# A change to a kernel

A Trainium2 kernel in raw Bass. Each change is traced through the code before it is run; then its result is given, and at the end why.

## The inputs

The reference program's inputs, by name, type and shape:

~~~text
x: float32 [8, 256, 256]
cond_8: float32 [8, 8]
L0_cond_skill_gate: float32 [8, 256, 1024]
L0_cond_skill_up: float32 [8, 256, 1024]
L0_cond_skill_down: float32 [8, 1024, 256]
L0_cond_shared_gate: float32 [256, 1024]
L0_cond_shared_up: float32 [256, 1024]
L0_cond_shared_down: float32 [1024, 256]
L0_attn_in_proj_weight: float32 [768, 256]
L0_attn_in_proj_bias: float32 [768]
L0_attn_out_w: float32 [256, 256]
L0_attn_out_b: float32 [256]
L0_cond2_W_base: float32 [256, 256]
L0_cond2_b_base: float32 [256]
L0_cond2_As: float32 [8, 16, 256]
L0_cond2_Bs: float32 [8, 256, 16]
L0_ffn_Ws1: float32 [256, 1024]
L0_ffn_bs1: float32 [1024]
L0_ffn_Ws2: float32 [512, 256]
L0_ffn_bs2: float32 [256]
L0_ffn_We1: float32 [12, 256, 1536]
L0_ffn_be1: float32 [12, 1536]
L0_ffn_We2: float32 [12, 768, 256]
L0_ffn_be2: float32 [12, 256]
L0_ffn_Wr: float32 [256, 12]
L0_ffn_br: float32 [12]
~~~

## The kernel

This version passes the check below. Parts that the changes do not touch are left out, as marked.

~~~python
from contextlib import ExitStack
import numpy as np
import concourse.bass as bass
from concourse import mybir
F32 = mybir.dt.float32
F32R = mybir.dt.float32r
I32 = mybir.dt.int32
U32 = mybir.dt.uint32
ALU = mybir.AluOpType
ACT = mybir.ActivationFunctionType
AX_X = mybir.AxisListType.X
ds = bass.ds
P = 128
B, S, D = 8, 256, 256
T = B * S
C = D // P
TT = T // P
COND_E, COND_I, COND_K = 8, 1024, 2
PAIR = 2 * P
# ... lines 20 to 22 left out
COND_PAIRS = COND_I // PAIR
# ... lines 24 to 27 left out
SGP = S // SG
GRP = 16
NG = SGP // GRP
SGT = SGP * B
LR = 16
LORA_SCALE = 2.0
E, HS, HR = 12, 512, 768
TAU = 1.5
ES = 256
# ... lines 37 to 39 left out
BLK = 512
NB = T // BLK
C_ID, C_MASK, C_HEADS = 0, P, 2 * P
# ... lines 43 to 52 left out
S_W, S_ROW, S_N = D, D + 1, D + 2
V_BQ, V_BK, V_OB, V_BB, V_BA, V_BG, V_W = 0, 2, 4, 6, 8, 12, 16
R_BV, R_BS2, R_BR, R_W = 0, D, 2 * D, 2 * D + E
W_QKV, W_O, W_B, W_A, W_L, W_W = 0, 1536, 2048, 2560, 2816, 3072
class Chip:
    def __init__(self, ins, out):
        self.xT = ins["xT"]
# ... lines 60 to 71 left out
def stage_cond(nc, k):
    with ExitStack() as ctx:
# ... lines 74 to 77 left out
        def sem(name):
            return ctx.enter_context(nc.semaphore("a_" + name))
        RING = 4
        NQ = 2 * MLPS * COND_PAIRS
        BQ = NQ // 2
        XP = COND_PAIRS * COND_K
# ... lines 84 to 101 left out
        w_hi = sb("w_hi", [P, RING + COND_PAIRS, CHUNK], F32R)
        w_lo = sb("w_lo", [P, RING + COND_PAIRS, CHUNK], F32R)
        x_raw = [sb(f"x_raw{i}", [P, C, S]) for i in range(2)]
        x_hi = [sb(f"x_hi{i}", [P, C, S], F32R) for i in range(2)]
        x_lo = [sb(f"x_lo{i}", [P, C, S], F32R) for i in range(2)]
        g_act = [sb(f"g_act{i}", [P, 2 * S]) for i in range(2)]
        hid = [sb(f"hid{i}", [P, 2 * S]) for i in range(2)]
        h_hi = [sb(f"h_hi{i}", [P, 2 * S], F32R) for i in range(2)]
        h_lo = [sb(f"h_lo{i}", [P, 2 * S], F32R) for i in range(2)]
        ps_g = [ps(f"ps_g{i}", [P, 2 * S]) for i in range(2)]
        ps_u = [ps(f"ps_u{i}", [P, 2 * S]) for i in range(2)]
        ps_d = [ps(f"ps_d{i}", [P, C, S]) for i in range(2)]
# ... lines 114 to 118 left out
        rows_in = sem("rows_in")
        w_bc = sem("w_bc")
        w_col_ok = sem("w_col_ok")
        raw_in = [sem(f"raw_in{i}") for i in range(RING)]
        x_in = [sem(f"x_in{i}") for i in range(2)]
        w_hi_ok = sem("w_hi_ok")
        w_lo_ok = sem("w_lo_ok")
        x_hi_ok = sem("x_hi_ok")
        x_lo_ok = sem("x_lo_ok")
        gu_ok = sem("gu_ok")
        gelu_ok = sem("gelu_ok")
        hid_ok = sem("hid_ok")
        h_hi_ok = sem("h_hi_ok")
        h_lo_ok = sem("h_lo_ok")
        down_ok = sem("down_ok")
        c_ok = sem("c_ok")
        par_in = sem("par_in")
        empty = sem("empty")
        x_out = sem("x_out")
        ident1 = sb("ident1", [1, P])
        U = ES // P
        slots = sb("slots", [P, U, S_N])
        block = ctx.enter_context(nc.Block())
        @block.sync
# ... lines 143 to 158 stand in the diff
                    at = half * XP + n
                    sp.wait_ge(w_lo_ok, it * (6 * XP) + 3 * (at + 1))
                    sp.dma_start(w_raw[n % RING][:, :], k.cond_w[ds(e, 1), n % COND_PAIRS].rearrange("e p n -> (e p) n")
                                 ).then_inc(raw_in[n % RING], 16)
            def next_x(b, half):
                sp.wait_ge(x_lo_ok, b - 1)
                sp.dma_start(x_raw[half][:, :, :], k.xT[:, :, ds(b * S, S)]).then_inc(x_in[half], 16)
            with sp.Fori(0, STEPS - 1) as it:
                for half in range(2):
                    expert = [sp.value_load(i_row[0:1, ds(it * 4 + half * 2 + j, 1)], min_val=0, max_val=COND_E - 1)
                              for j in range(COND_K)]
                    batch(it, half)
                    next_x(it * 2 + half + 2, half)
            for half in range(2):
                b = 2 * (STEPS - 1) + half
                expert = [sp.value_load(i_row[0:1, 2 * b + j:2 * b + j + 1], min_val=0, max_val=COND_E - 1)
                          for j in range(COND_K)]
                batch(STEPS - 1, half)
            sp.wait_ge(par_in, 64)
        @block.gpsimd
        def _(pool):
            pool.wait_ge(route, 12)
            pool.dma_start(w_row[0:1, :].rearrange("o (b m) -> o b m", b=B), wk3[:, :]).then_inc(rows_in, 16)
            pool.dma_start(i_row[0:1, :].rearrange("o (b m) -> o b m", b=B), top_i[:, 0:COND_K]).then_inc(rows_in, 16)
# ... lines 183 to 185 left out
            pool.tensor_copy(slots[:, :, S_ROW:S_N].bitcast(U32), k.head_sb[:, C_PAD:C_HEAD].unsqueeze(2)
                             ).then_inc(empty, 1)
            pool.wait_ge(empty, 2)
            x_v = k.x_slots.rearrange("(t u p) d -> p t u d", u=U, p=P)
# ... lines 190 to 192 left out
            pool.dma_start(k.out[T:T + ES, :].rearrange("(u p) d -> p u d", p=P), slots[:, :, 0:D]).then_inc(x_out, 16)
            pool.wait_ge(x_out, 16 * NT + 16)
        @block.scalar
        def _(act):
# ... lines 197 to 199 left out
            def weight_heads(slot, raw, landed):
                act.wait_ge(raw_in[raw], landed)
                for i in range(3):
                    act.activation(w_hi[:, slot, i * PIECE:(i + 1) * PIECE],
                                   w_raw[raw][:, i * PIECE:(i + 1) * PIECE], ACT.Copy).then_inc(w_hi_ok, 1)
            def x_heads(half, landed):
                act.wait_ge(x_in[half], landed)
                act.activation(x_hi[half][:, :, :], x_raw[half][:, :, :], ACT.Copy).then_inc(x_hi_ok, 1)
            weight_heads(RING, 0, 16)
            x_heads(0, 16)
            for m in range(1, COND_PAIRS):
                weight_heads(RING + m, m, 16)
            def step(it, last):
                for q in range(NQ):
# ... lines 214 to 218 left out
                    act.activation(h_hi[q % 2][:, :], hid[q % 2][:, :], ACT.Copy).then_inc(h_hi_ok, 1)
# ... lines 220 to 230 left out
        def _(dve):
# ... lines 232 to 236 left out
            dve.sem_inc(hid_ok, 2)
            dve.sem_inc(c_ok, 2)
# ... lines 239 to 258 left out
            def x_tails(half, b):
                dve.wait_ge(x_hi_ok, b + 1)
                dve.tensor_tensor(x_lo[half][:, :, :], x_raw[half][:, :, :], x_hi[half][:, :, :].bitcast(F32),
# ... lines 262 to 264 left out
            for m in range(1, COND_PAIRS):
# ... lines 266 to 269 left out
            def step(it, last):
                for q in range(NQ):
                    half, ql = divmod(q, BQ)
                    m = ql // COND_PAIRS
# ... lines 274 to 282 left out
                    if 0 <= n < XP:
                        weight_tails(n % RING, n % RING, it * (6 * XP) + 3 * (COND_PAIRS + half * XP + n))
# ... lines 285 to 295 left out
        def _(pe):
            pe.sem_inc(down_ok, 2)
            def gate_up(it, q):
# ... lines 299 to 301 left out
                if ql >= COND_PAIRS:
                    n = ql - COND_PAIRS
                    slot = n % RING
                    pe.wait_ge(w_lo_ok, it * (6 * XP) + 3 * (COND_PAIRS + half * XP + n + 1))
# ... lines 306 to 309 left out
                for dst, off in ((ps_g[q % 2], 0), (ps_u[q % 2], PIECE)):
                    for i in range(2):
                        for c in range(C):
                            cols = slice(off + c * PAIR + i * P, off + c * PAIR + (i + 1) * P)
                            wh, wl = w_hi[:, slot, cols], w_lo[:, slot, cols]
                            o = dst[:, i * S:(i + 1) * S]
# ... lines 316 to 319 left out
            def down(it, q):
                half, ql = divmod(q, BQ)
                slot = (ql - COND_PAIRS) % RING if ql >= COND_PAIRS else RING + ql
# ... lines 323 to 325 left out
                for d in range(C):
                    for i in range(2):
                        cols = slice(2 * PIECE + i * D + d * P, 2 * PIECE + i * D + (d + 1) * P)
                        wh, wl = w_hi[:, slot, cols], w_lo[:, slot, cols]
                        hh, hl = h_hi[q % 2][:, i * S:(i + 1) * S], h_lo[q % 2][:, i * S:(i + 1) * S]
# ... lines 331 to 337 left out
            pe.wait_ge(rows_in, 32)
# ... lines 339 to 347 left out
def span(start, n):
    return slice(start, start + n) if isinstance(start, int) else ds(start, n)
# ... lines 350 to 353 left out
def stage_attention(nc, k):
    with ExitStack() as ctx:
# ... lines 356 to 359 left out
        def sem(name):
            return ctx.enter_context(nc.semaphore("b_" + name))
        ROWS = 32
        NJ = P // ROWS
        NS = NG * NJ
# ... lines 365 to 374 left out
        x_raw = sb("x_raw", [P, C, B, SGP])
        qq = sb("qq", [P, C, SGT])
        qm = [sb(f"qm{i}", [P, C, 2, P]) for i in range(2)]
# ... lines 378 to 397 left out
        x_in = sem("x_in")
# ... lines 399 to 402 left out
        qm_ok = [sem(f"qm{o}_ok") for o in range(2)]
# ... lines 404 to 429 left out
        def _(sp):
            sp.dma_start(sh_raw[:, :], k.shared_w[0]).then_inc(sh_in, 16)
            sp.dma_start(k.cst[:, :], k.consts).then_inc(cst_in, 16)
            x_v = k.xT.rearrange("p c (b s) -> p c b s", b=B)
            with sp.Fori(0, SG) as it:
                sp.wait_ge(x2_ok, it * 2 + 2)
                for c in range(C):
                    sp.dma_start(x_raw[:, c, :, :], x_v[:, c, :, ds(it * SGP, SGP)]).then_inc(x_in, 16)
# ... lines 438 to 442 left out
        def block_of(it, c):
            return grouped(k.c_sb[:, :, c, span(it * SGP, SGP)])
# ... lines 445 to 455 left out
        def _(pool):
            pool.sem_inc(sm_lo_ok, 2)
            pool.sem_inc(alo_ok, 2)
# ... lines 459 to 475 left out
                                   ).then_inc(alo_ok, 1)
            def step(it, last):
                for n in range(NS):
                    pool.wait_ge(sm_hi_ok, it * NS + n + 1)
                    pool.tensor_tensor(sm_lo[n % 4][:, :, :], sm[n % 2][:, :, :], sm_hi[n % 4][:, :, :].bitcast(F32),
                                       ALU.subtract).then_inc(sm_lo_ok, 1)
                    if n >= 2 * NJ + LAG and (n - LAG) % NJ == 0:
                        attended_tails(it, (n - LAG) // NJ - 2)
                attended_tails(it, NG - 2)
                attended_tails(it, NG - 1)
                if not last:
                    value_tails(it + 1)
            value_tails(0)
            with pool.Fori(0, SG - 1) as it:
                step(it, False)
            step(SG - 1, True)
        @block.scalar
        def _(act):
            def c_heads(it):
                for c in range(C):
                    act.activation(by_group(c_hi[:, c, :]), block_of(it, c), ACT.Copy).then_inc(c_hi_ok, 1)
# ... lines 497 to 509 stand in the diff
                masked(it, 0)
                masked(it, 1)
                for e in range(C):
                    act.wait_ge(pj_ok, it * 8 + e + 3)
                    act.activation(kk[:, e, :], ps_a[e][:, :], ACT.Relu, bias=k.vec_sb[:, V_BK + e:V_BK + e + 1]
                                   ).then_inc(qk_ok, 1)
            def value_heads(it):
                for g in range(NG):
                    act.wait_ge(v_ok, it * NG + g + 1)
                    for o in range(2):
                        ins = act.activation(v_hi[:, g, :, o, o * HD:(o + 1) * HD], v_raw[:, g, :, o, :], ACT.Copy)
                    ins.then_inc(v_hi_ok, 1)
            def numerators(it, g):
                act.wait_ge(pv_ok, it * NS + (g + 1) * NJ + 4)
                act.wait_ge(n_ok, it * NG + g + 1)
                for j in range(NJ):
                    ins = act.activation(num[j * ROWS:(j + 1) * ROWS, :, :],
                                         ps_o[g % 2][0:ROWS, j, :, :], ACT.Copy)
                ins.then_inc(num_ok, 1)
            def attended_heads(it, g):
                act.wait_ge(n_ok, it * NG + g + 2)
                act.activation(at_hi[:, :, g * P:(g + 1) * P], an[g % 2][:, :, :], ACT.Copy).then_inc(ahi_ok, 1)
            def step(it, last):
                for n in range(NS):
                    act.wait_ge(m_ok, it * NS + n + 3)
                    act.wait_ge(pv_ok, it * NS + n + 1)
                    act.activation(sm_hi[n % 4][:, :, :], sm[n % 2][:, :, :], ACT.Copy).then_inc(sm_hi_ok, 1)
                    if n + 2 < NS:
                        act.wait_ge(s_ok, it * NS + n + 2)
                        masked(it, n + 2)
# ... lines 540 to 546 left out
                    if last and n < LATE:
# ... lines 548 to 550 left out
                        act.activation(hi, raw, ACT.Copy).then_inc(late_hi_ok, 1)
# ... lines 552 to 564 left out
            for i in range(WN // BLK):
                cols = slice(i * BLK, (i + 1) * BLK)
                act.activation(w_hi[:, cols], k.attn_raw[:, cols], ACT.Copy).then_inc(w_hi_ok, 1)
            queries_keys(0)
            act.wait_ge(ones_ok, 1)
            value_heads(0)
            with act.Fori(0, SG - 1) as it:
                step(it, False)
            step(SG - 1, True)
        @block.vector
        def _(dve):
            dve.sem_inc(m_ok, 2)
            dve.sem_inc(n_ok, 1)
            dve.sem_inc(den_ok, 2)
            dve.sem_inc(x2_ok, 2)
            dve.sem_inc(qm_ok[1], 1)
            mask = k.head_sb[:, C_MASK:C_MASK + P].unsqueeze(1).broadcast_to([P, 4, P])
            def c_tails(it):
                for c in range(C):
                    dve.wait_ge(c_hi_ok, it * 2 + c + 1)
                    dve.tensor_tensor(by_group(c_lo[:, c, :]), block_of(it, c), by_group(c_hi[:, c, :]).bitcast(F32),
                                      ALU.subtract).then_inc(c_lo_ok, 1)
            def masked(it, n):
                g, j = divmod(n, NJ)
                head = C_HEADS + 2 * j + 1
                dve.tensor_scalar(qm[n % 2][:, :, 1, :], qq[:, :, g * P:(g + 1) * P], k.head_sb[:, head:head + 1],
                                  None, ALU.mult).then_inc(qm_ok[1], 1)
# ... lines 592 to 598 stand in the diff
                    dve.wait_ge(pj_ok, it * 8 + g + 5)
                    dve.tensor_tensor(v_raw[:, g, :, :, :].rearrange("p h o d -> p (h o d)"), ps_a[g % 2][:, 0:D],
                                      k.rows_sb[:, R_BV:R_BV + D], ALU.add).then_inc(v_ok, 1)
            def norm(it, g, part):
                if part == 0:
                    dve.wait_ge(pv_ok, it * NS + (g + 1) * NJ + 4)
                if part < 2:
                    for j in (2 * part, 2 * part + 1):
                        ins = dve.tensor_scalar(den[j * ROWS:(j + 1) * ROWS, :, :], ps_o[g % 2][ROWS:VW, j, :, :],
                                                EPS, None, ALU.max)
                    if part == 1:
                        ins.then_inc(den_ok, 1)
                    return
                if part == 2:
                    dve.wait_ge(den_ok, it * NG + g + 3)
                dve.reciprocal(rec[:, part - 2, :], den[:, part - 2, :]).then_inc(rec_ok, 1)
                if part == 3:
                    dve.wait_ge(rec_ok, it * (2 * NG) + 2 * g + 2)
                    dve.wait_ge(num_ok, it * NG + g + 3)
                    dve.wait_ge(alo_ok, it * NG + g + 1)
                    dve.tensor_tensor(an[g % 2][:, :, :], num[:, :, :], rec[:, :, :], ALU.mult).then_inc(n_ok, 1)
            def step(it, last):
                for n in range(NS):
                    dve.wait_ge(s_ok, it * NS + n + 2)
# ... lines 623 to 629 stand in the diff
                    if not last and n == 3:
                        c_tails(it + 1)
                    if last and n < LATE:
                        dve.wait_ge(late_hi_ok, n + 1)
                        hi, lo, raw = late_piece(n)
                        dve.tensor_tensor(lo, raw, hi.bitcast(F32), ALU.subtract).then_inc(late_lo_ok, 1)
                for m in range(NS - NJ - LAG, NS - 4):
                    norm(it, *divmod(m, 4))
                if not last:
                    first_masked(it + 1)
                for part in range(4):
                    norm(it, NG - 1, part)
                if not last:
                    values(it + 1)
                dve.wait_ge(x_in, it * 32 + 32)
                for e in range(C):
                    dve.wait_ge(o_ok, it * 2 + e + 3)
                    dve.tensor_tensor(grouped(k.x2[:, e, :, span(it * SGP, SGP)]), by_group(o_tmp[e][:, :]),
                                      grouped(x_raw[:, e, :, :]), ALU.add).then_inc(x2_ok, 1)
            dve.memset(frame[:, :, :], 0.0).then_inc(zero_ok, 1)
            dve.wait_ge(zero_ok, 1)
            for o in range(2):
# ... lines 652 to 668 left out
        def _(pe):
            pe.sem_inc(s_ok, 1)
            pe.sem_inc(pv_ok, 4)
            pe.sem_inc(o_ok, 2)
            pe.sem_inc(num_ok, 2)
            def query_key(it, n):
                e, base = n % 2, (n // 2) * D
# ... lines 676 to 678 left out
                else:
                    pe.wait_ge(qk_ok, it * 4 + n - 1)
                for c in range(C):
                    cols = slice(c * 3 * D + base + e * P, c * 3 * D + base + (e + 1) * P)
                    mm = three(pe, ps_a[n % 2][:, :], w_hi[:, cols], w_lo[:, cols], c_hi[:, c, :], c_lo[:, c, :],
                               c == 0, c == C - 1)
                mm.then_inc(pj_ok, 1)
            def value(it, g):
                if g < 2:
                    pe.wait_ge(qk_ok, it * 4 + g + 3)
                else:
                    pe.wait_ge(v_ok, it * NG + g - 1)
                tok = slice(g * P, (g + 1) * P)
                for c in range(C):
                    cols = slice(c * 3 * D + 2 * D, (c + 1) * 3 * D)
                    mm = three(pe, ps_a[g % 2][:, 0:D], c_hi[:, c, tok], c_lo[:, c, tok], w_hi[:, cols], w_lo[:, cols],
                               c == 0, c == C - 1)
                mm.then_inc(pj_ok, 1)
            def scores(it, n):
                g, j = divmod(n, NJ)
                tok = slice(g * P, (g + 1) * P)
# ... lines 700 to 706 stand in the diff
                                   start=True, stop=True)
                mm.then_inc(s_ok, 1)
            def pv(it, n):
                g, j = divmod(n, NJ)
                if j == 0:
                    pe.wait_ge(num_ok, it * NG + g + 1)
                    pe.wait_ge(den_ok, it * NG + g + 1)
                    pe.wait_ge(v_lo_ok, it * NG + g + 1)
                pe.wait_ge(sm_lo_ok, it * NS + n + 3)
                for e in range(C):
                    for o in range(2):
                        s, pair = 2 * e + o, e * (H // 4) + j
                        out = ps_o[g % 2][:, j, e, :]
                        vh, vl = v_hi[:, g, pair, o, :], v_lo[:, g, pair, o, :]
                        pe.matmul(out, vh, sm_hi[n % 4][:, s, :], start=(j % 2 == 0 and s == 0), stop=False,
                                  skip_group_check=True)
                        pe.matmul(out, vh, sm_lo[n % 4][:, s, :], start=False, stop=False, skip_group_check=True)
                        mm = pe.matmul(out, vl, sm_hi[n % 4][:, s, :], start=False, stop=(o == 1),
                                       skip_group_check=True)
                mm.then_inc(pv_ok, 1)
            def output(it, last):
                pe.wait_ge(alo_ok, it * NG + NG + 2)
                for e in range(C):
                    if not last:
                        pe.wait_ge(v_ok, it * NG + NG + NG - 1 + e)
                    for c in range(C):
                        cols = slice(W_O + c * D + e * P, W_O + c * D + (e + 1) * P)
# ... lines 734 to 736 left out
            def step(it, last):
                for n in range(NS):
# ... lines 739 to 744 left out
                pv(it, NS - 3)
                if not last:
                    query_key(it + 1, 1)
                pv(it, NS - 2)
                pv(it, NS - 1)
# ... lines 750 to 767 left out
def stage_lora(nc, k):
    with ExitStack() as ctx:
# ... lines 770 to 773 left out
        def sem(name):
            return ctx.enter_context(nc.semaphore("c_" + name))
        A0, L0 = W_A - W_B, W_L - W_B
        U = BLK // P
# ... lines 778 to 785 left out
        y = sb("y", [P, C, BLK])
        logit = sb("logit", [P, U, E])
        lt = sb("lt", [P, U, E])
        top = sb("top", [P, U, 8])
        top_i = sb("top_i", [P, U, 8], U32)
        idx = sb("idx", [P, U, 2])
        ps_h = ps("ps_h", [P, BLK])
        ps_y = [ps(f"ps_y{i}", [P, BLK]) for i in range(C)]
        ps_l = ps("ps_l", [P, U, E])
        ps_t = [ps(f"ps_t{i}", [P, 2, D]) for i in range(2)]
        par_in = sem("par_in")
        lw_ok = sem("lw_ok")
        x_hi_ok = sem("x_hi_ok")
        x_lo_ok = sem("x_lo_ok")
        h_ok = sem("h_ok")
        ha_ok = sem("ha_ok")
        ha_hi_ok = sem("ha_hi_ok")
        ha_lo_ok = sem("ha_lo_ok")
        ym_ok = sem("ym_ok")
        y_ok = sem("y_ok")
        y_hi_ok = sem("y_hi_ok")
        y_lo_ok = sem("y_lo_ok")
        lm_ok = sem("lm_ok")
# ... lines 809 to 814 stand in the diff
        def _(sp):
            sp.dma_start(lora_raw[:, :], k.lora_w).then_inc(par_in, 16)
            sp.dma_start(router[:, :, :], k.router).then_inc(par_in, 16)
        def cols_of(it):
            return span(it * BLK, BLK)
        def x2_of(it, c):
            return k.x2[:, c, it * 2:it * 2 + 2, :].rearrange("p b s -> p (b s)")
        @block.gpsimd
        def _(pool):
            pool.sem_inc(y_lo_ok, 2)
            with pool.Fori(0, NB) as it:
                for o in range(C):
                    pool.wait_ge(y_hi_ok, it * 2 + o + 1)
                    cols = ds(it * BLK, BLK)
                    pool.tensor_tensor(k.y_lo[:, o, cols], y[:, o, :], k.y_hi[:, o, cols].bitcast(F32), ALU.subtract
                                       ).then_inc(y_lo_ok, 1)
        @block.scalar
        def _(act):
            def x_heads(it):
                for c in range(C):
                    act.activation(x_hi[:, c, cols_of(it)], x2_of(it, c), ACT.Copy).then_inc(x_hi_ok, 1)
            def hidden_heads(it):
                act.wait_ge(ha_ok, it * 2 + 2)
                act.activation(ha_hi[:, :], ha[:, :], ACT.Copy).then_inc(ha_hi_ok, 1)
            def outputs(it):
                for o in range(C):
                    act.wait_ge(ym_ok, it * 2 + o + 1)
                    act.wait_ge(y_lo_ok, it * 2 + o + 1)
                    act.activation(y[:, o, :], ps_y[o][:, :], ACT.Identity, bias=k.vec_sb[:, V_BB + o:V_BB + o + 1]
                                   ).then_inc(y_ok, 1)
# ... lines 845 to 850 stand in the diff
            x_heads(NB - 1)
# ... lines 852 to 858 stand in the diff
            dve.sem_inc(lg_ok, 1)
            dve.sem_inc(yn_ok, 2)
            def x_tails(it):
                for c in range(C):
                    dve.wait_ge(x_hi_ok, it * 2 + c + 1)
                    dve.tensor_tensor(x_lo[:, c, cols_of(it)], x2_of(it, c), x_hi[:, c, cols_of(it)].bitcast(F32),
                                      ALU.subtract).then_inc(x_lo_ok, 1)
            def hidden(it):
                dve.wait_ge(h_ok, it + 1)
                for b in range(2):
                    cols = slice(b * S, (b + 1) * S)
                    dve.tensor_scalar(ha[:, cols], ps_h[:, cols], lora_w[:, span(it * 2 + b, 1)], None, ALU.mult
                                      ).then_inc(ha_ok, 1)
                dve.wait_ge(ha_hi_ok, it + 1)
                dve.tensor_tensor(ha_lo[:, :], ha[:, :], ha_hi[:, :].bitcast(F32), ALU.subtract).then_inc(ha_lo_ok, 1)
# ... lines 874 to 882 stand in the diff
                dve.tensor_tensor(logit[:, :, :], ps_l[:, :, :],
                                  k.rows_sb[:, R_BR:R_BR + E].unsqueeze(1).broadcast_to([P, U, E]), ALU.add
                                  ).then_inc(route, 1)
                dve.wait_ge(route, it * R + 1)
                dve.tensor_scalar(lt[:, :, :], logit[:, :, :], 1.0 / TAU, None, ALU.mult).then_inc(lg_ok, 1)
                dve.wait_ge(lg_ok, it + 2)
                turned(it)
                for u in range(U):
                    ins = dve.max(top[:, u, :], lt[:, u, :])
                ins.then_inc(route, 1)
                dve.wait_ge(route, it * R + 2)
                dve.tensor_tensor(k.dif[:, tiles], top[:, :, 1], top[:, :, 0], ALU.subtract)
                for u in range(U):
                    ins = dve.max_index(top_i[:, u, :], top[:, u, :], lt[:, u, :])
                ins.then_inc(route, 1)
                dve.wait_ge(route, it * R + 3)
                dve.tensor_copy(idx[:, :, :], top_i[:, :, 0:2]).then_inc(route, 1)
                dve.wait_ge(route, it * R + 4)
                iota = k.cst[:, C_IOTA:C_IOTA + E].unsqueeze(1).broadcast_to([P, U, E])
                for j in range(2):
                    dve.tensor_tensor(k.one_hot[j][:, tiles, :], iota, idx[:, :, j:j + 1].broadcast_to([P, U, E]),
                                      ALU.is_equal)
# ... lines 905 to 912 left out
            with dve.Fori(0, NB - 1) as it:
                hidden(it + 1)
                choices(it)
            choices(NB - 1)
        @block.tensor
        def _(pe):
            def base(it):
# ... lines 920 to 923 left out
                               x_lo[:, c, cols_of(it)], c == 0, c == C - 1)
                mm.then_inc(h_ok, 1)
                for o in range(C):
                    if not (isinstance(it, int) and it == 0):
                        pe.wait_ge(y_ok, it * 2 + o - 1)
                    for c in range(C):
                        cols = slice(c * D + o * P, c * D + (o + 1) * P)
                        three(pe, ps_y[o][:, :], k.lora_hi[:, cols], k.lora_lo[:, cols], x_hi[:, c, cols_of(it)],
                                   x_lo[:, c, cols_of(it)], c == 0, False)
            def lora(it):
                pe.wait_ge(ha_lo_ok, it + 1)
                for o in range(C):
                    cols = slice(L0 + o * P, L0 + (o + 1) * P)
                    three(pe, ps_y[o][:, :], k.lora_hi[:, cols], k.lora_lo[:, cols], ha_hi[:, :], ha_lo[:, :], False,
                          True).then_inc(ym_ok, 1)
            def finish(it):
                pe.wait_ge(y_ok, it * 2 + 2)
                pe.wait_ge(lg_ok, it + 1)
                for u in range(U):
                    for c in range(C):
                        mm = pe.matmul(ps_l[:, u, :], y[:, c, u * P:(u + 1) * P], router[:, c, :],
                                       start=(c == 0), stop=(c == C - 1))
                mm.then_inc(lm_ok, 1)
                for i in range(2):
                    pe.wait_ge(yn_ok, it * 2 + i + 1)
                    for u in range(2):
                        for c in range(C):
                            tok = slice((2 * i + u) * P, (2 * i + u + 1) * P)
                            mm = pe.transpose(ps_t[i][:, u, c * P:(c + 1) * P], y[:, c, tok],
                                              k.head_sb[:, C_ID:C_ID + P])
                    mm.then_inc(t_ok, 1)
            base(0)
            lora(0)
            pe.wait_ge(par_in, 32)
            with pe.Fori(0, NB - 1) as it:
                base(it + 1)
                finish(it)
                lora(it + 1)
            finish(NB - 1)
def stage_route(nc, k):
    with ExitStack() as ctx:
        def sb(name, shape, dt=F32):
            return ctx.enter_context(nc.sbuf_tensor("d_" + name, shape, dt))
        def ps(name, shape, dt=F32):
            return ctx.enter_context(nc.psum_tensor("d_" + name, shape, dt))
        def sem(name):
            return ctx.enter_context(nc.semaphore("d_" + name))
        NI = HS // P
        U = BLK // P
# ... lines 973 to 976 left out
        both = sb("both", [P, TT, E])
# ... lines 978 to 981 left out
        tiles = sb("tiles", [P, E])
# ... lines 983 to 992 left out
        x_raw = sb("x_raw", [P, C, BLK])
        base = [sb(f"base{i}", [P, 2, D]) for i in range(2)]
# ... lines 995 to 1003 left out
        ps_o = [ps(f"ps_o{i}", [P, 2, D]) for i in range(2)]
        ps_r = [ps(f"ps_r{i}", [P, TT, E]) for i in range(2)]
        x_in = sem("x_in")
# ... lines 1007 to 1023 left out
        def _(sp):
            out_v = k.out[0:T, :].rearrange("(t p) d -> p t d", p=P)
            def load(it):
                for c in range(C):
                    sp.dma_start(x_raw[:, c, :], k.x2[:, c, span(it * 2, 2), :].rearrange("p b s -> p (b s)")
                                 ).then_inc(x_in, 16)
            def store(it):
                for i in range(2):
                    sp.wait_ge(base_ok, it * 2 + i + 3)
                    sp.dma_start(out_v[:, span(it * U + 2 * i, 2), :], base[i][:, :, :]).then_inc(base_out[i], 16)
            for i in range(2):
                sp.sem_inc(base_out[i], 16)
            load(0)
            with sp.Fori(0, NB - 1) as it:
# ... lines 1038 to 1040 left out
            store(NB - 1)
            for i in range(2):
                sp.wait_ge(base_out[i], 16 * NB + 16)
        @block.gpsimd
        def _(pool):
            pool.wait_ge(pos_ok, 2)
            for n in range(TT):
                for j in range(2):
                    pool.indirect_dma_start(out=k.x_slots, out_offset=bass.IndirectOffsetOnAxis(ap=pos[j][:, n:n + 1], axis=0),
                                            in_=k.y_nat[j][:, n, :], in_offset=None).then_inc(moved, 16)
            pool.wait_ge(moved, 16 * 2 * TT)
        @block.scalar
        def _(act):
            act.activation(ex[:, :], k.dif[:, :], ACT.Exp).then_inc(exped, 1)
            with act.Fori(0, NB) as it:
                for i in range(NI):
# ... lines 1057 to 1061 left out
                    act.activation(h_hi[i % 2][:, :], hid[i % 2][:, :], ACT.Copy).then_inc(h_hi_ok, 1)
        @block.vector
        def _(dve):
# ... lines 1065 to 1069 left out
            dve.sem_inc(hid_ok, 2)
            dve.sem_inc(base_ok, 2)
# ... lines 1072 to 1076 left out
            for j, gate in enumerate((gate0, gate1)):
                dve.tensor_copy(k.y_nat[j][:, :, S_W:S_ROW], gate[:, :].unsqueeze(2))
                dve.tensor_copy(k.y_nat[j][:, :, S_ROW:S_N].bitcast(U32), cst[:, C_TOK:C_TOK + TT].unsqueeze(2))
# ... lines 1080 to 1086 left out
            then(dve.tensor_reduce(tiles[:, :], more[:, :, :], AX_X, ALU.add))
            then(dve.tensor_tensor_scan(tend[:, :], cst[:, C_ONE:C_ONE + E], tiles[:, :], 0.0, ALU.mult, ALU.add))
            then(dve.tensor_tensor(tbeg[:, :], tend[:, :], tiles[:, :], ALU.subtract))
# ... lines 1090 to 1104 left out
            with dve.Fori(0, NB) as it:
# ... lines 1106 to 1113 left out
                for i in range(2):
                    dve.wait_ge(base_out[i], it * 16 + 16)
                    dve.tensor_tensor(base[i][:, :, :], ps_o[i][:, :, :],
                                      rows[:, R_BS2:R_BS2 + D].unsqueeze(1).broadcast_to([P, 2, D]), ALU.add
                                      ).then_inc(base_ok, 1)
        @block.tensor
        def _(pe):
            pe.sem_inc(down_ok, 2)
            def act_gate(it, i):
                j, t = divmod(i, ITP)
                pe.wait_ge(hid_ok, it * NI + i + 1)
                tok = span((it + i // NI) * BLK, BLK)
                i, j = i % NI, j % (NI // ITP)
                for dst, off in ((ps_a[i % 2], 0), (ps_g[i % 2], PIECE)):
                    for c in range(C):
                        cols = slice(off + c * PAIR + t * P, off + c * PAIR + (t + 1) * P)
                        wh, wl = w_hi[:, j, cols], w_lo[:, j, cols]
                        pe.matmul(dst[:, :], wh, k.y_hi[:, c, tok], start=(c == 0), stop=False)
                        pe.matmul(dst[:, :], wh, k.y_lo[:, c, tok], start=False, stop=False)
                        mm = pe.matmul(dst[:, :], wl, k.y_hi[:, c, tok], start=False, stop=(c == C - 1))
                mm.then_inc(ag_ok, 1)
            def down(it, i):
                j, t = divmod(i, ITP)
                pe.wait_ge(h_lo_ok, it * NI + i + 1)
                cols = slice(2 * PIECE + t * D, 2 * PIECE + (t + 1) * D)
                wh, wl = w_hi[:, j, cols], w_lo[:, j, cols]
                for u in range(U):
                    tok = slice(u * P, (u + 1) * P)
                    hh, hl = h_hi[i % 2][:, tok], h_lo[i % 2][:, tok]
                    o = ps_o[u // 2][:, u % 2, :]
                    last = i == NI - 1
                    pe.matmul(o, hh, wh, start=False, stop=False, skip_group_check=True)
                    pe.matmul(o, hh, wl, start=False, stop=False, skip_group_check=True)
                    mm = pe.matmul(o, hl, wh, start=False, stop=last, skip_group_check=True)
                mm.then_inc(down_ok, 1)
            def residual(it):
                pe.wait_ge(x_in, it * 32 + 32)
                pe.wait_ge(base_ok, it * 2 + 2)
                for u in range(U):
                    for c in range(C):
                        mm = pe.matmul(ps_o[u // 2][:, u % 2, c * P:(c + 1) * P], x_raw[:, c, u * P:(u + 1) * P],
# ... lines 1155 to 1166 stand in the diff
                        act_gate(it, i + 1)
                    if i == 0:
                        residual(it)
                    down(it, i)
            with pe.Fori(0, NB - 1) as it:
                step(it, False)
            step(NB - 1, True)
def stage_experts(nc, k):
    with ExitStack() as ctx:
        def sb(name, shape, dt=F32):
            return ctx.enter_context(nc.sbuf_tensor("e_" + name, shape, dt))
        def ps(name, shape, dt=F32):
            return ctx.enter_context(nc.psum_tensor("e_" + name, shape, dt))
        def sem(name):
            return ctx.enter_context(nc.semaphore("e_" + name))
        NP = FFN_PAIRS
        RING = 2 * NP
        NQ = 2 * NP
        STEPS = NT // 2
        U = ES // P
        assert NT == 2 * STEPS + 1
# ... lines 1188 to 1190 left out
        ident = k.head_sb[:, C_ID:C_ID + P]
        b1 = sb("b1", [P, RING, B1])
        b2 = [sb(f"b2_{i}", [P, D]) for i in range(2)]
        x_raw = [sb(f"x_raw{i}", [P, U, S_N]) for i in range(2)]
        wgt = [sb(f"wgt{i}", [P, U]) for i in range(2)]
        row = [sb(f"row{i}", [P, U], U32) for i in range(2)]
        b2w = [sb(f"b2w{i}", [P, U, D]) for i in range(2)]
# ... lines 1198 to 1203 left out
        yo = [sb(f"yo{i}", [P, U, D]) for i in range(2)]
        ps_a = [ps(f"ps_a{i}", [P, 2, ES]) for i in range(2)]
        ps_g = [ps(f"ps_g{i}", [P, 2, ES]) for i in range(2)]
        ps_o = [ps(f"ps_o{i}", [P, U, D]) for i in range(2)]
        ps_t = ps("ps_t", [P, C, ES])
        raw_in = [sem(f"raw_in{i}") for i in range(RING)]
        b_in = [sem(f"b_in{i}") for i in range(2)]
        x_in = [sem(f"x_in{i}") for i in range(2)]
# ... lines 1212 to 1214 left out
        t_ok = sem("t_ok")
# ... lines 1216 to 1230 left out
        x_v = k.x_slots.rearrange("(t u p) d -> p t u d", u=U, p=P)
# ... lines 1232 to 1239 left out
        def is_last(it, q, tiles=1):
            return isinstance(it, int) and it == STEPS - 1 and q >= NP + NQ - tiles * NP
# ... lines 1242 to 1244 left out
        def _(sp):
            def tile(it, half):
                t = it * 2 + half
                tt = span(t, 1)
                e = sp.value_load(k.tile_e[0:1, tt], min_val=0, max_val=E - 1)
                sp.wait_ge(meta_ok, t + 1)
                sp.dma_start(x_raw[half][:, :, :], x_v[:, tt, :, :].rearrange("p o u d -> p (o u) d")
                             ).then_inc(x_in[half], 16)
# ... lines 1253 to 1262 left out
        def _(pool):
            pool.sem_inc(wd_lo_ok, RING)
            pool.sem_inc(meta_ok, 2)
            pool.sem_inc(yo_free, 2)
            def bias(it, half):
                e = pool.value_load(k.tile_e[0:1, span(it * 2 + half, 1)], min_val=0, max_val=E - 1)
                pool.dma_start(b2[half % 2][:, :], k.be2[ds(e, 1), :].broadcast_to([P, D])
                               ).then_inc(b_in[half % 2], 16)
            def may_take(it, half):
                pool.wait_ge(x_in[half % 2], it * 16 + 16 * (1 + half // 2))
                pool.wait_ge(t_ok, it * 2 + half + 3)
            def take(it, half):
                b = half % 2
                pool.tensor_copy(wgt[b][:, :].unsqueeze(2), x_raw[b][:, :, S_W:S_ROW])
                pool.tensor_copy(row[b][:, :].unsqueeze(2), x_raw[b][:, :, S_ROW:S_N].bitcast(U32)
# ... lines 1278 to 1282 left out
            def weighted_bias(it, half):
                b = half % 2
                for u in range(U):
# ... lines 1286 to 1289 left out
            def add(it, half):
                b = half % 2
                for u in range(U):
# ... lines 1293 to 1301 left out
            def pair(it, q):
# ... lines 1303 to 1321 left out
                if j == 2 and not is_first(it, q):
                    pool.sem_inc(yo_free, 1)
# ... lines 1324 to 1335 left out
        def _(act):
            def weight_heads(slot, landed, pieces=range(3)):
                act.wait_ge(raw_in[slot], landed)
                for i in pieces:
                    cols = slice(i * PIECE, (i + 1) * PIECE)
                    act.activation(w_hi[:, slot, cols], w_raw[slot][:, cols], ACT.Copy).then_inc(w_hi_ok, 1)
            def x_heads(it, half):
                act.wait_ge(t_ok, it * 2 + half + 3)
                act.activation(x_hi[half % 2][:, :, :], ps_t[:, :, :], ACT.Copy).then_inc(x_hi_ok, 1)
            def pair(it, q):
# ... lines 1346 to 1355 left out
                for i in range(2):
                    act.wait_ge(hid_ok, it * (2 * NQ) + 2 * q + i + 5)
                    act.activation(h_hi[q % 2][:, i, :], hid[q % 2][:, i, :], ACT.Copy).then_inc(h_hi_ok, 1)
# ... lines 1359 to 1367 left out
        def _(dve):
            dve.sem_inc(x_lo_ok, 1)
            dve.sem_inc(hid_ok, 4)
            dve.sem_inc(yo_ok, 2)
# ... lines 1372 to 1378 left out
            def x_tails(it, half):
                dve.wait_ge(x_hi_ok, it * 2 + half + 1)
                dve.tensor_tensor(x_lo[half % 2][:, :, :], ps_t[:, :, :], x_hi[half % 2][:, :, :].bitcast(F32),
                                  ALU.subtract).then_inc(x_lo_ok, 1)
            def copy_out(it, half):
# ... lines 1384 to 1387 left out
                for u in range(U):
# ... lines 1389 to 1414 left out
        def _(pe):
            pe.sem_inc(t_ok, 2)
            pe.sem_inc(down_ok, 2)
            def turn(it, half):
                pe.wait_ge(x_in[half % 2], it * 16 + 16 * (1 + half // 2))
                pe.wait_ge(x_lo_ok, it * 2 + half + 1)
                for u in range(U):
                    for c in range(C):
                        mm = pe.transpose(ps_t[:, c, u * P:(u + 1) * P], x_raw[half % 2][:, u, c * P:(c + 1) * P], ident)
                mm.then_inc(t_ok, 1)
# ... lines 1425 to 1438 left out
            def down(it, q):
# ... lines 1440 to 1444 left out
                for i in range(2):
                    pe.wait_ge(h_lo_ok, it * (2 * NQ) + 2 * q + i + 1)
                    cols = slice(2 * PIECE + i * D, 2 * PIECE + (i + 1) * D)
                    wh, wl = w_hi[:, slot, cols], w_lo[:, slot, cols]
                    for u in range(U):
# ... lines 1450 to 1465 left out
def program(nc, ins, out):
# ... lines 1467 to 1470 left out
    with ExitStack() as ctx:
# ... lines 1472 to 1474 left out
        k.head_sb = sb("head_sb", [P, C_HEAD])
        with ExitStack() as inner:
# ... lines 1477 to 1481 left out
            k.c_sb = sb("c_sb", [P, B, C, S])
            stage_cond(nc, k)
            k.cst = sb("cst", [P, C_W])
            k.x2 = sb("x2", [P, C, B, S])
# ... lines 1486 to 1490 left out
            k.y_nat = [sb(f"y_nat{j}", [P, TT, S_N]) for j in range(2)]
# ... lines 1492 to 1516 left out
def packed(**i):
# ... lines 1518 to 1526 left out
    cond = [mlp(g[e], u[e], d[e], COND_PAIRS) for e in range(COND_E)]
    cond.append(mlp(f["L0_cond_shared_gate"], f["L0_cond_shared_up"], f["L0_cond_shared_down"], COND_PAIRS))
# ... lines 1529 to 1531 left out
    bs = f["L0_cond2_Bs"].transpose(0, 2, 1).reshape(P, D)
    ffn = np.stack([mlp(w1[e][:, :HR], w1[e][:, HR:], w2[e], FFN_PAIRS) for e in range(E)])
    rows = np.concatenate([qkv_b[2 * D:], f["L0_ffn_bs2"], f["L0_ffn_br"]])
    arrays = {
        "xT": halves(f["x"].reshape(T, D).T),
# ... lines 1537 to 1541 left out
        "attn_w": cat(halves(f["L0_attn_in_proj_weight"].T), halves(f["L0_attn_out_w"].T),
                      halves(f["L0_cond2_W_base"].T), halves(f["L0_cond2_As"].reshape(P, D).T), bs),
        "vec": cat(col(qkv_b[:D]), col(qkv_b[D:2 * D]), col(f["L0_attn_out_b"]), col(f["L0_cond2_b_base"]),
# ... lines 1545 to 1552 left out
def kernel(**inputs):
# ... lines 1554 to 1557 left out
    ins = {n: nc.dram_tensor("in_" + n, a.shape, F32, kind="ExternalInput").ap() for n, a in arrays.items()}
    out = nc.dram_tensor("out", (T + ES, D), F32, kind="ExternalOutput").ap()
    program(nc, ins, out)
    r = _run(nc, [{"in_" + n: a for n, a in arrays.items()}], core_ids=[0])
    return r.results[0]["out"][:T].reshape(B, S, D)
~~~

## The check

Each version is built for the chip and then run in the instruction-level simulator with its race detector on. The run must end, and the outputs must be finite and agree with the reference within bounds. A version can fail by a data race, a semaphore race, a deadlock, NaN or inf, wrong values, a read of memory that it has not written, or a refusal by the build. The simulator fills memory that was never written with NaN and refuses most reads of bytes that still belong to an earlier tile.

## Change 1, to the kernel above

~~~diff
--- before.py
+++ after.py
@@ -143,16 +143,21 @@
         def _(sp):
             sp.dma_start(cond[:, :], k.cond_8).then_inc(cond_in, 16)
             sp.dma_start(ident1[:, :], k.consts[0:1, C_ONE:C_ONE + P]).then_inc(ones_in, 16)
-            for m in range(COND_PAIRS):
-                if m == 1:
-                    for b in range(2):
-                        sp.dma_start(x_raw[b][:, :, :], k.xT[:, :, b * S:(b + 1) * S]).then_inc(x_in[b], 16)
+            def shared(m):
                 sp.dma_start(w_raw[m][:, :], k.cond_w[COND_E, m]).then_inc(raw_in[m], 16)
+            def first_x(b):
+                sp.dma_start(x_raw[b][:, :, :], k.xT[:, :, b * S:(b + 1) * S]).then_inc(x_in[b], 16)
+            shared(0)
+            first_x(0)
+            shared(1)
+            sp.wait_ge(rows_in, 32)
+            shared(2)
+            shared(3)
+            first_x(1)
             sp.dma_start(k.attn_raw[:, :], k.attn_w).then_inc(par_in, 16)
             sp.dma_start(k.vec_sb[:, :], k.vec).then_inc(par_in, 16)
             sp.dma_start(k.rows_sb[:, :], k.rows).then_inc(par_in, 16)
             sp.dma_start(k.head_sb[:, :], k.consts[:, 0:C_HEAD]).then_inc(par_in, 16)
-            sp.wait_ge(rows_in, 32)
             def batch(it, half):
                 for n in range(XP):
                     e = expert[n // COND_PAIRS]
@@ -497,13 +502,15 @@
             def masked(it, n):
                 g, j = divmod(n, NJ)
                 head = C_HEADS + 2 * j
-                act.activation(qm[n % 2][:, :, 0, :], qq[:, :, g * P:(g + 1) * P], ACT.Copy,
-                               scale=k.head_sb[:, head:head + 1]).then_inc(qm_ok[0], 1)
+                for o in range(2 - n % 2):
+                    ins = act.activation(qm[n % 2][:, :, o, :], qq[:, :, g * P:(g + 1) * P], ACT.Copy,
+                                         scale=k.head_sb[:, head + o:head + o + 1])
+                ins.then_inc(qm_ok[0], 1)
             def queries_keys(it):
                 for e in range(C):
                     act.wait_ge(pj_ok, it * 8 + e + 1)
                     act.wait_ge(s_ok, it * NS + 1)
-                    act.wait_ge(qm_ok[1], it * NS + 1)
+                    act.wait_ge(qm_ok[1], it * (NS // 2) + 1)
                     act.activation(qq[:, e, :], ps_a[e][:, :], ACT.Relu, bias=k.vec_sb[:, V_BQ + e:V_BQ + e + 1]
                                    ).then_inc(qk_ok, 1)
                 act.wait_ge(qk_ok, it * 4 + 2)
@@ -592,7 +599,6 @@
             def first_masked(it):
                 dve.wait_ge(qk_ok, it * 4 + 2)
                 dve.wait_ge(s_ok, it * NS + 1)
-                masked(it, 0)
                 masked(it, 1)
             def values(it):
                 for g in range(NG):
@@ -623,7 +629,7 @@
                     dve.wait_ge(sm_lo_ok, it * NS + n + 1)
                     dve.tensor_tensor(sm[n % 2][:, :, :], ps_s[n % 2][:, :].rearrange("p (h t) -> p h t", h=4), mask,
                                       ALU.mult).then_inc(m_ok, 1)
-                    if n + 2 < NS:
+                    if n + 2 < NS and n % 2 == 1:
                         masked(it, n + 2)
                     if n >= NJ + LAG:
                         norm(it, *divmod(n - NJ - LAG, 4))
@@ -700,7 +706,7 @@
                 if n == 0:
                     pe.wait_ge(qk_ok, it * 4 + 4)
                 pe.wait_ge(qm_ok[0], it * NS + n + 1)
-                pe.wait_ge(qm_ok[1], it * NS + n + 2)
+                pe.wait_ge(qm_ok[1], it * (NS // 2) + (n + 1) // 2 + 1)
                 pe.wait_ge(m_ok, it * NS + n + 1)
                 for e in range(C):
                     mm = pe.matmul(ps_s[n % 2][:, e * 2 * P:(e + 1) * 2 * P], kk[:, e, tok], qm[n % 2][:, e, :, :],
@@ -809,6 +815,7 @@
         lg_ok = sem("lg_ok")
         t_ok = sem("t_ok")
         yn_ok = sem("yn_ok")
+        yn2_ok = sem("yn2_ok")
         route = sem("route")
         block = ctx.enter_context(nc.Block())
         @block.sync
@@ -845,6 +852,11 @@
                 for o in range(C):
                     act.wait_ge(y_ok, it * 2 + o + 1)
                     act.activation(k.y_hi[:, o, span(it * BLK, BLK)], y[:, o, :], ACT.Copy).then_inc(y_hi_ok, 1)
+            def second_copy(it):
+                for i in range(2):
+                    act.wait_ge(yn_ok, it * 2 + i + 3)
+                    tiles = span(it * U + 2 * i, 2)
+                    act.activation(k.y_nat[1][:, tiles, 0:D], k.y_nat[0][:, tiles, 0:D], ACT.Copy).then_inc(yn2_ok, 1)
             for n in range(NB - 1):
                 x_heads(n)
             hidden_heads(0)
@@ -852,7 +864,9 @@
             with act.Fori(0, NB - 1) as it:
                 outputs(it)
                 hidden_heads(it + 1)
+                second_copy(it)
             outputs(NB - 1)
+            second_copy(NB - 1)
         @block.vector
         def _(dve):
             R = 4
@@ -874,9 +888,7 @@
             def turned(it):
                 for i in range(2):
                     dve.wait_ge(t_ok, it * 2 + i + 1)
-                    for j in range(2):
-                        ins = dve.tensor_copy(k.y_nat[j][:, span(it * U + 2 * i, 2), 0:D], ps_t[i][:, :, :])
-                    ins.then_inc(yn_ok, 1)
+                    dve.tensor_copy(k.y_nat[0][:, span(it * U + 2 * i, 2), 0:D], ps_t[i][:, :, :]).then_inc(yn_ok, 1)
             def choices(it):
                 tiles = span(it * U, U)
                 dve.wait_ge(lm_ok, it + 1)
@@ -1155,12 +1167,12 @@
                                        cst[:, C_ID:C_ID + P], start=(u % 2 == 0 and c == 0), stop=False,
                                        skip_group_check=True)
                 mm.then_inc(res_ok, 1)
-            act_gate(0, 0)
             pe.wait_ge(both_ok, 1)
             flat = both[:, :, :].rearrange("p t e -> p (t e)")
             pe.matmul(ps_r[0][:, :, :].rearrange("p t e -> p (t e)"), cst[:, C_TRI:C_TRI + P], flat, start=True, stop=True)
             pe.matmul(ps_r[1][:, :, :].rearrange("p t e -> p (t e)"), cst[:, C_ONE:C_ONE + P], flat, start=True, stop=True
                       ).then_inc(ranks, 1)
+            act_gate(0, 0)
             def step(it, last):
                 for i in range(NI):
                     if not (last and i == NI - 1):
~~~

### Trace

1. Hunks in order.
- stage_cond SP: the loads are reordered, and `sp.wait_ge(rows_in, 32)` moves ahead of `shared(2)`, `shared(3)`, `first_x(1)` and the four `par_in` loads. Touches `w_raw`, `x_raw`, `raw_in`, `x_in`.
- Attention ACT `masked`: even n writes planes 0 and 1 of `qm[0]`, odd n writes plane 0 of `qm[1]`. The `qm_ok[1]` wait becomes `it*(NS//2)+1`.
- DVE `first_masked`: `masked(it, 0)` is dropped.
- DVE `step`: `masked` runs only for odd n.
- PE `scores`: new `qm_ok[1]` count.
- stage_lora: new semaphore `yn2_ok`.
- ACT `second_copy`: copies `y_nat[0]` to `y_nat[1]` after `yn_ok`.
- Its calls, inside the loop and after it.
- DVE `turned`: writes only `y_nat[0]`.
- stage_route PE: `act_gate(0, 0)` moves behind the two `ps_r` matmuls.

2. Can the earlier `rows_in` wait close a cycle? Pool increments `rows_in` twice by 16 after `pool.wait_ge(route, 12)`. Issued before the wait are `cond`, `ident1`, `shared(0)`, `first_x(0)` and `shared(1)`.
- ACT order: `weight_heads(RING, 0, 16)`, `x_heads(0, 16)`, then m=1..3 (COND_PAIRS = 1024/256 = 4). The m=2 call blocks on `raw_in[2]`, which now needs `rows_in`. ACT's part in routing can only sit in lines 197 to 199, ahead of all these calls, or later in `step`.
- DVE: lines 239 to 258 come before `x_tails` and the loop at 265 that handles the shared tails.
- PE: `pe.wait_ge(rows_in, 32)` at line 338 stands ahead of lines 339 to 347, which hold calls of `gate_up` and `down`. Any matmul that `route` needs would have to stand ahead of it.
- So by position the producers of `route` precede every use of slots 2 and 3.
- The lines that raise `route` are left out. Whether any of them waits on `par_in` cannot be read.
- The printed `par_in` wait is `sp.wait_ge(par_in, 64)` at the end of SP, still reached with four increments. Pool uses `k.head_sb` only after its `rows_in` DMAs.
- The printed lines show no cycle.

3. Counts on SP. Each of `raw_in[0..3]` and `x_in[0..1]` still gets one initial 16. `batch` still runs after the `rows_in` wait, so `value_load(i_row…)` stays covered. These counts are unchanged.

4. Attention sizes. `pj_ok` advances 8 per trip: 4 `query_key` plus NG `value`, so NG = 4. NJ = 128/32 = 4 and NS = 16.

5. `qm_ok[1]` count. The seed is 1. DVE now increments at `masked(it,1)` and at n = 1,3,…,13 (targets 3..15), which is 8 = NS//2 per trip. After target m (odd) of trip it the value is 1 + 8·it + (m+1)/2.
- PE n=0, it=0: waits for 1, the seed. `qm[0]` is ACT's alone, covered by `qm_ok[0] >= 1`.
- n=1: waits for 2 = 1+1, which matches target 1.
- n=2: waits for (3//2)+1 = 2, already met.
- n=3: waits for 3 = target 3.
- n=15: waits for 9 = target 15.
- it=1, n=1: waits for 8+1+1 = 10 = 1+8+1.
- ACT's `it*8+1` equals all of the previous trip's DVE reads of `qq` done, so the overwrite of `qq` is guarded.

6. `qm_ok[0]`. There is still one increment per `masked`, on the last activation. For even n it sits on plane 1, with plane 0 issued just before. The Trainium skill (PSUM — Partial Sum Buffer) calls the ScalarE queue strict FIFO and says that updates attached to an instruction fire on its completion. The two writes are disjoint planes, so they do not conflict with each other. PE waits for `it*NS+n+1`, the count after target n.
- For odd n, `range(1)` gives o=0 and `ins` is bound.
- The scale column `head+1` is `C_HEADS+2j+1`, the column DVE used. It is a [P,1] SBUF operand on ScalarE, and the product is the same.

7. Does ACT's new write of `qm[0]` plane 1 overrun PE's read? In `step`, `act.wait_ge(s_ok, it*NS+n+2)` precedes `masked(it, n+2)`. With seed 1, that value means `scores(it, n)` has finished, and that was the last reader of `qm[n%2]`. At a trip start, `act.wait_ge(s_ok, it*NS+1)` covers all of the previous trip's scores. The read of `qq` follows `act.wait_ge(qk_ok, it*4+2)`. Both hazards close on these waits. DVE no longer touches `qm[0]`, and it writes only plane 1 of `qm[1]` after its own `s_ok` wait.

8. `yn_ok` count. The seed is 2, with one increment per i, so the value after (it,i) is 2·it+i+3. `second_copy` waits for exactly that: 3 and 4 at it=0, and 9 and 10 at it=3 (NB = 4). The final total is 10. The tiles are `it*4+2i`, width 2, the same span DVE wrote. PE's `yn_ok >= it*2+i+1` still means the previous copy out of `ps_t[i]` is done. All 16 tiles of `y_nat[1][:, :, 0:D]` get written. An fp32 Copy from SBUF to SBUF on ScalarE is a legal operand pair.

9. Does blocking ACT in `second_copy(it)` deadlock? It needs DVE `turned(it)` inside `choices(it)`.
- DVE first runs `hidden(it+1)`. That needs `h_ok` from `base(it+1)` and `ha_hi_ok >= it+2` from `hidden_heads(it+1)`, which ACT issues before `second_copy(it)`.
- `choices(it)` needs `lm_ok` and `t_ok` from PE `finish(it)`. That needs `y_ok >= 2it+2` from `outputs(it)`, already issued, `lg_ok >= it+1` from the seed or `choices(it-1)`, and `yn_ok` from the previous trip.
- `base(it+1)` waits for `y_ok >= 2it+1+o`, also from `outputs(it)`.
- Nothing here needs `outputs(it+1)`, so the chain runs. Last trip: `outputs(3)`, `finish(3)`, `choices(3)`, `second_copy(3)`.

10. Neighbours of the copy. While ACT reads tiles of (it,i), DVE writes other tiles of `y_nat[0]`, so the bytes are disjoint. No line waits on `yn2_ok`. The readers of `y_nat[1]` are the indirect DMAs in stage_route, after `pos_ok`. By the printed lines, ordering therefore rests on the block boundary between stages. `k.y_lo`, `k.one_hot` and `k.x2` cross stages with no printed semaphore either. The last `one_hot` writes carry no increment at all, whereas the copy carries one. What the boundary does is not printed, and the Trainium skill does not say. stage_route's writes to columns `S_W:S_N` are disjoint from `0:D`.

11. stage_route PE. The `ps_r` matmuls wait on `both_ok`, a DVE product from the setup before its loop. DVE's seed `sem_inc(hid_ok, 2)` comes earlier still, so `act_gate(0,0)`, needing `hid_ok >= 1`, passes in either order. `both` comes from routing data and does not depend on `ag_ok` in any printed line. The banks `ps_r`, `ps_a` and `ps_g` are separate tensors, and `ag_ok` counts are unchanged. No wait for this stage's weights is printed. `act_gate(0,0)` now only runs later, behind the same `hid_ok` wait.

12. Weighing. Every printed count matches, and no fault is certain. The possible faults are a cycle in stage_cond, if unseen routing lines wait on `par_in`, and an unordered `y_nat[1]` across the stage boundary. Neither is shown by printed code. The riskiest new access is ACT's read of `y_nat[0]`, closed by `act.wait_ge(yn_ok, it * 2 + i + 3)`. The forecast is a pass.

Verdict before the run: it passes the check (chance of passing: 77 in 100).

### Result

The version passed the check.

## Why change 1 passed

A near version failed with a data race:

~~~text
PsumBankConflict: PSUM bank conflict (core 0): DVE READ(c_ps_t0) and the earlier Activation READ(c_ps_t0) both use PSUM bank 4, partitions 0-31, and nothing orders them: the earlier instruction is Activation instruction #736 and engine DVE is only synchronized with Activation instructions through #735.
Prior Instruction I-5620 : ACT Activation out=[dt.float32@y_nat1_set:R[Activation_tmp_5618][[4128, 128], [258, 2], [1, 256]]] in=[dt.float32@c_ps_t0_set:[[512, 128], [1, 512]], 0, 1, 0] func=ActivationFunctionType.Copy  update:S[c_yn1_ok]++1
[cut]
~~~

From that version to this one (the hunks that bear on the fault; 2 others are left out):

~~~diff
--- before.py
+++ after.py
@@ -852,10 +853,9 @@
                     act.wait_ge(y_ok, it * 2 + o + 1)
                     act.activation(k.y_hi[:, o, span(it * BLK, BLK)], y[:, o, :], ACT.Copy).then_inc(y_hi_ok, 1)
-            def turned(it):
+            def second_copy(it):
                 for i in range(2):
-                    act.wait_ge(t_ok, it * 2 + i + 1)
-                    act.activation(k.y_nat[1][:, span(it * U + 2 * i, 2), 0:D], ps_t[i][:, :, :], ACT.Copy
-                                   ).then_inc(yn_ok[1], 1)
-            act.sem_inc(yn_ok[1], 2)
+                    act.wait_ge(yn_ok, it * 2 + i + 3)
+                    tiles = span(it * U + 2 * i, 2)
+                    act.activation(k.y_nat[1][:, tiles, 0:D], k.y_nat[0][:, tiles, 0:D], ACT.Copy).then_inc(yn2_ok, 1)
             for n in range(NB - 1):
                 x_heads(n)
@@ -889,5 +889,5 @@
                 for i in range(2):
                     dve.wait_ge(t_ok, it * 2 + i + 1)
-                    dve.tensor_copy(k.y_nat[0][:, span(it * U + 2 * i, 2), 0:D], ps_t[i][:, :, :]).then_inc(yn_ok[0], 1)
+                    dve.tensor_copy(k.y_nat[0][:, span(it * U + 2 * i, 2), 0:D], ps_t[i][:, :, :]).then_inc(yn_ok, 1)
             def choices(it):
                 tiles = span(it * U, U)
@@ -958,6 +958,5 @@
                 mm.then_inc(lm_ok, 1)
                 for i in range(2):
-                    for j in range(2):
-                        pe.wait_ge(yn_ok[j], it * 2 + i + 1)
+                    pe.wait_ge(yn_ok, it * 2 + i + 1)
                     for u in range(2):
                         for c in range(C):
~~~

The easiest break was the second copy of the transposed tiles into `k.y_nat[1]`. In the near version ACT and DVE both read `ps_t[i]`, each after the same wait on `t_ok >= it * 2 + i + 1`. That wait orders each reader after PE's transposes but not after the other reader. The message names the pair: DVE READ(c_ps_t0) and Activation READ(c_ps_t0), I-5620, bank 4, partitions 0-31, with nothing ordering them.

The deciding rule comes from the message and from the Trainium skill (PSUM — Partial Sum Buffer). Two engines may not touch one bank × quadrant at the same time, even read against read; colliding readers raise `PSUM_COLLISION` and mostly get wrong data. In the original kernel DVE made both copies, so `ps_t` had one reader.

This version keeps DVE as the only reader. ACT copies from SBUF `k.y_nat[0]` after `act.wait_ge(yn_ok, it * 2 + i + 3)`. With the seed of 2, `yn_ok` equals 2·it+i+3 once DVE's copy (it, i) completes: 3 and 4 on the first trip, 9 and 10 on the last. PE's `pe.wait_ge(yn_ok, it * 2 + i + 1)` then covers the bank's only reader before the next transposes. No chip run is shown (not run).

The trace in hindsight. Step 8 decided it: it counted `yn_ok` (3, 4 … 9, 10) against ACT's wait and took the copy as SBUF to SBUF. It did not state that this keeps a second engine off `ps_t`, which is what the near version violated. Step 2 rested on left-out routing lines and argued by position. Step 10 rested on the unprinted stage boundary. The pass settles these for the simulator: no cycle through the earlier `rows_in` wait, and no race on `k.y_nat[1]` between stages although no printed line waits on `yn2_ok`.

To carry over. When part of a PSUM evacuation moves to a second engine, check that the two engines never read the same bank × quadrant unordered; a shared wait on the matmul's semaphore does not order them against each other. If the second engine copies from SBUF instead, recount its wait against the first copy's semaphore, seed included.
